# A change to a kernel

A Trainium2 kernel in Tile for eight cores. Each change is traced through the code before it is run; then its result is given, and at the end why.

## The inputs

From the reference program:

~~~python
kernel_name = 'mk_macaron_d1_jaxref_r4_8cde1e'
~~~

The reference program's inputs, by name, type and shape, before any split over the cores:

~~~text
L0_attn_x: bfloat16 [2, 2048, 256]
L0_attn_in_proj_w: bfloat16 [1024, 256]
L0_attn_conv_w: bfloat16 [512, 4]
L0_attn_conv_b: bfloat16 [512]
L0_attn_x_proj_w: bfloat16 [96, 512]
L0_attn_dt_proj_w: bfloat16 [512, 64]
L0_attn_dt_proj_b: bfloat16 [512]
L0_attn_A_log: bfloat16 [512, 16]
L0_attn_D: bfloat16 [512]
L0_attn_out_proj_w: bfloat16 [256, 512]
L0_attn_c_fc_w: bfloat16 [512, 256]
L0_attn_c_proj_w: bfloat16 [256, 512]
L0_ffn_gate_w: bfloat16 [8, 256]
L0_ffn_gate_b: bfloat16 [8]
L0_ffn_W1: bfloat16 [8, 256, 1024]
L0_ffn_b1: bfloat16 [8, 1024]
L0_ffn_W2: bfloat16 [8, 1024, 256]
L0_ffn_b2: bfloat16 [8, 256]
~~~

## The kernel

This version passes the check below. Lines that stand in the diff are not repeated here, as marked.

~~~python
from contextlib import ExitStack, contextmanager
# ... lines 2 to 7 stand in the diff
    tile_mesh_reducescatter_device,
)
BF = mybir.dt.bfloat16
F32 = mybir.dt.float32
U32 = mybir.dt.uint32
I32 = mybir.dt.int32
ALU = mybir.AluOpType
AF = mybir.ActivationFunctionType
AX = mybir.AxisListType
G8 = [list(range(8))]
CAP = 640
NH = 10
RMS_EPS = 1.1920928955078125e-07
def input_shard_spec():
    q = ("core_b", "hbm")
    a = ("core_a", "core_b", "hbm")
    return {
        "L0_attn_x": ("core_a", q, None),
        "L0_ffn_W1": (a, None, None),
        "L0_ffn_b1": (a, None),
        "L0_ffn_W2": (a, None, None),
        "L0_ffn_b2": (a, None),
        "L0_attn_conv_w": (q, None),
        "L0_attn_conv_b": (q,),
        "L0_attn_x_proj_w": (None, q),
        "L0_attn_dt_proj_w": (q, None),
        "L0_attn_dt_proj_b": (q,),
        "L0_attn_A_log": (q, None),
        "L0_attn_D": (q,),
    }
class K:
    def __init__(self, tc, ins, outs, es):
        self.tc, self.nc, self.ins, self.out = tc, tc.nc, ins, outs[0]
        self.cst = es.enter_context(tc.sbuf_pool(name="cst", bufs=1))
        self.keep = es.enter_context(tc.sbuf_pool(name="keep", bufs=1))
        self.st = es.enter_context(tc.sbuf_pool(name="st", bufs=3))
        self.dr = es.enter_context(tc.tile_pool(name="dr", bufs=1, space=bass.MemoryType.DRAM))
        self.pa = es.enter_context(tc.psum_pool(name="pa", bufs=4))
        self.pb = es.enter_context(tc.psum_pool(name="pb", bufs=4))
        self.nt = 0
    def ps(self, shape, dt=F32, pool=None):
        self.nt += 1
        if pool is None:
            return self.pa.tile(shape, dt, name=f"psa{self.nt}", tag="a")
        return pool.tile(shape, dt, name=f"psb{self.nt}", tag="b")
    def setup(self):
        nc, ins, c = self.nc, self.ins, self.cst
        self.pid = nc.partition_id()
        self.b4 = (self.pid // 4) * 4
        self.q = self.pid % 4
        self.xin = c.tile([128, 4, 256], BF, name="xin")
        nc.sync.dma_start(out=self.xin[:], in_=ins["L0_attn_x"][0].rearrange("(k p) d -> p k d", p=128))
        self.gw = c.tile([8, 256], BF, name="gw")
        nc.scalar.dma_start(out=self.gw[:], in_=ins["L0_ffn_gate_w"][:, :])
        self.gbb = c.tile([1, 8], BF, name="gbb")
        nc.scalar.dma_start(out=self.gbb[:], in_=ins["L0_ffn_gate_b"][:].unsqueeze(0))
        self.W1 = c.tile([128, 2, 1024], BF, name="W1")
        nc.sync.dma_start(out=self.W1[:], in_=ins["L0_ffn_W1"][0].rearrange("(k p) f -> p k f", p=128))
        self.W2 = c.tile([128, 8, 256], BF, name="W2")
        nc.sync.dma_start(out=self.W2[:], in_=ins["L0_ffn_W2"][0].rearrange("(k p) d -> p k d", p=128))
        self.b1b = c.tile([8, 128], BF, name="b1b")
        nc.scalar.dma_start(out=self.b1b[:], in_=ins["L0_ffn_b1"][0].rearrange("(k p) -> k p", p=128))
        self.b2 = c.tile([1, 256], BF, name="b2")
        nc.scalar.dma_start(out=self.b2[:], in_=ins["L0_ffn_b2"][:, :])
        self.idf = c.tile([128, 128], F32, name="idf")
        nc.gpsimd.memset(self.idf[:], 1.0)
        nc.gpsimd.affine_select(out=self.idf[:], in_=self.idf[:], pattern=[[-1, 128]], compare_op=ALU.is_equal,
                                fill=0.0, base=0, channel_multiplier=1)
        self.idb = c.tile([128, 128], BF, name="idb")
        nc.vector.tensor_copy(self.idb[:], self.idf[:])
        self.eps = c.tile([128, 2], F32, name="eps")
        nc.vector.memset(self.eps[:, 0:1], 1e-5)
        nc.vector.memset(self.eps[:, 1:2], RMS_EPS)
        self.ones = c.tile([128, 128], BF, name="ones")
        nc.vector.memset(self.ones[:], 1.0)
        self.onesf = c.tile([1, 128], F32, name="onesf")
        nc.vector.memset(self.onesf[:], 1.0)
        self.U = c.tile([128, 128], BF, name="U")
        nc.gpsimd.affine_select(out=self.U[:], in_=self.ones[:], pattern=[[1, 128]], compare_op=ALU.is_ge,
                                fill=0.0, base=0, channel_multiplier=-1)
        io = c.tile([128, 128], I32, name="io_i")
        nc.gpsimd.iota(io[:], pattern=[[1, 128]], base=0, channel_multiplier=0)
        self.iof = c.tile([128, 128], F32, name="iof")
        nc.vector.tensor_copy(self.iof[:], io[:])
        iop = c.tile([128, 1], I32, name="iop_i")
        nc.gpsimd.iota(iop[:], pattern=[[0, 1]], base=0, channel_multiplier=1)
        self.iop = c.tile([128, 1], F32, name="iop")
        nc.vector.tensor_copy(self.iop[:], iop[:])
        self.ecol = c.tile([128, 1], F32, name="ecol")
# ... lines 97 to 110 stand in the diff
        self.gwT = c.tile([128, 2, 8], F32, name="gwT")
        p = self.ps([128, 2, 8])
        for k in range(2):
            nc.tensor.transpose(p[:, k, :], gwf[:, k * 128:(k + 1) * 128], self.idf[0:8, 0:8])
        nc.vector.tensor_copy(self.gwT[:], p[:])
        self.gb = c.tile([1, 8], F32, name="gb")
        nc.vector.tensor_copy(self.gb[:], self.gbb[:])
        b1f = c.tile([8, 128], F32, name="b1f")
        nc.vector.tensor_copy(b1f[:], self.b1b[:])
        p = self.ps([128, 8])
        nc.tensor.transpose(p[:], b1f[:], self.idf[0:8, 0:8])
        self.b1 = c.tile([128, 8], F32, name="b1")
        nc.vector.tensor_copy(self.b1[:], p[:])
    def tr(self, dst, srcs, ev):
        nc = self.nc
        n, w = len(srcs), srcs[0].shape[0]
        rows = srcs[0].shape[1]
        p = self.ps([rows, n, w], BF)
        for i, s in enumerate(srcs):
            nc.tensor.transpose(p[:, i, :], s, self.idb[0:w, 0:w])
        if ev == "v":
            nc.vector.tensor_copy(dst, p[:])
        else:
            nc.scalar.copy(dst, p[:])
    def setup_mamba(self):
        nc, ins, c = self.nc, self.ins, self.cst
        ld = nc.sync
        winx = c.tile([128, 256], BF, name="winx")
        ld.dma_start(out=winx[:], in_=ins["L0_attn_in_proj_w"][bass.ds(self.q * 128, 128), :])
        winz = c.tile([128, 256], BF, name="winz")
        ld.dma_start(out=winz[:], in_=ins["L0_attn_in_proj_w"][bass.ds(self.q * 128 + 512, 128), :])
        small = c.tile([128, 4 + 1 + 1 + 16 + 1], BF, name="small")
        with nc.allow_non_contiguous_dma("small vectors"):
            ld.dma_start(out=small[:, 0:4], in_=ins["L0_attn_conv_w"][:, :])
            ld.dma_start(out=small[:, 4:5], in_=ins["L0_attn_conv_b"][:].unsqueeze(1))
            ld.dma_start(out=small[:, 5:6], in_=ins["L0_attn_dt_proj_b"][:].unsqueeze(1))
            ld.dma_start(out=small[:, 6:22], in_=ins["L0_attn_A_log"][:, :])
            ld.dma_start(out=small[:, 22:23], in_=ins["L0_attn_D"][:].unsqueeze(1))
        xpw = c.tile([96, 128], BF, name="xpw")
        ld.dma_start(out=xpw[:], in_=ins["L0_attn_x_proj_w"][:, :])
        dtw = c.tile([128, 64], BF, name="dtw")
        ld.dma_start(out=dtw[:], in_=ins["L0_attn_dt_proj_w"][:, :])
        wo = c.tile([128, 2, 512], BF, name="wo")
        ld.dma_start(out=wo[:], in_=ins["L0_attn_out_proj_w"].rearrange("(k p) e -> p k e", p=128))
        cf = c.tile([128, 4, 256], BF, name="cf")
        ld.dma_start(out=cf[:], in_=ins["L0_attn_c_fc_w"].rearrange("(k p) d -> p k d", p=128))
        cp = c.tile([128, 2, 512], BF, name="cp")
        ld.dma_start(out=cp[:], in_=ins["L0_attn_c_proj_w"].rearrange("(k p) e -> p k e", p=128))
        sm = c.tile([128, 23], F32, name="sm")
        nc.vector.tensor_copy(sm[:], small[:])
        self.conv_b, self.dt_b = sm[:, 4:5], sm[:, 5:6]
        self.A = c.tile([128, 16], F32, name="A")
        nc.scalar.activation(self.A[:], sm[:, 6:22], AF.Exp)
        nc.vector.tensor_scalar(self.A[:], self.A[:], -1.0, None, ALU.mult)
        self.diagD = c.tile([128, 128], BF, name="diagD")
        nc.vector.tensor_scalar(self.diagD[:], self.idf[:], sm[:, 22:23], None, ALU.mult)
        wk4 = c.tile([128, 4, 256], BF, name="wk4")
        for k in range(4):
            nc.vector.tensor_scalar(wk4[:, k, :], winx[:], sm[:, k:k + 1], None, ALU.mult)
        self.WkT = c.tile([128, 4, 2, 128], BF, name="WkT")
        for k in range(4):
            self.tr(self.WkT[:, k], [wk4[:, k, 0:128], wk4[:, k, 128:256]], "v")
        self.WzT = c.tile([128, 2, 128], BF, name="WzT")
        self.tr(self.WzT[:], [winz[:, 0:128], winz[:, 128:256]], "v")
        self.xpT = c.tile([128, 1, 96], BF, name="xpT")
        self.tr(self.xpT[:], [xpw[:]], "v")
        self.dtT = c.tile([64, 1, 128], BF, name="dtT")
        self.tr(self.dtT[:], [dtw[:]], "v")
        self.woT = c.tile([128, 4, 256], BF, name="woT")
        self.cfT = c.tile([128, 2, 512], BF, name="cfT")
        self.cpT = c.tile([128, 4, 256], BF, name="cpT")
        for j in range(4):
            self.tr(self.woT[:, j].rearrange("p (a b) -> p a b", a=2),
                    [wo[:, k, j * 128:(j + 1) * 128] for k in range(2)], "s")
            self.tr(self.cpT[:, j].rearrange("p (a b) -> p a b", a=2),
                    [cp[:, k, j * 128:(j + 1) * 128] for k in range(2)], "s")
        for k in range(2):
# ... lines 188 to 193 stand in the diff
        mv = self.st.tile([128, 4, 2], F32, name=f"{name}_mv", tag="bnmv")
        for k in range(4):
            nc.vector.bn_stats(st[:, k, :], x[:, k, :])
            nc.vector.bn_aggr(mv[:, k, :], st[:, k, :])
        return mv
    def rsqrt(self, out, v, e):
# ... lines 200 to 210 stand in the diff
        nc = self.nc
        mv = self.stats(x, name)
        ms = self.st.tile([128, 4, 1], F32, name=f"{name}_ms", tag="ms")
        nc.vector.tensor_tensor(ms[:], mv[:, :, 0:1], mv[:, :, 0:1], ALU.mult)
        nc.vector.tensor_tensor(ms[:], ms[:], mv[:, :, 1:2], ALU.add)
        rs = self.st.tile([128, 4, 1], F32, name=f"{name}_rs", tag="rs")
        self.rsqrt(rs, ms[:], 1)
        for k in range(4):
            nc.vector.tensor_scalar(out[:, k, :], x[:, k, :], rs[:, k, :], None, ALU.mult)
    @contextmanager
    def scope(self, name, **pools):
        old = {k: getattr(self, k, None) for k in pools}
        with ExitStack() as es:
            for k, n in pools.items():
                setattr(self, k, es.enter_context(self.tc.sbuf_pool(name=f"{name}_{k}", bufs=n, reuse_waits="tile")))
# ... lines 226 to 244 stand in the diff
            for t in range(4):
                nc.tensor.transpose(p[:, t * 128:(t + 1) * 128], xnf[:, t, k * 128:(k + 1) * 128], self.idf[:])
            nc.scalar.copy(xT[:, k, :], p[:])
        lp = self.ps([128, 4, 8])
        for t in range(4):
            for k in range(2):
                nc.tensor.matmul(lp[:, t, :], xT[:, k, t * 128:(t + 1) * 128], self.gwT[:, k, :],
                                 start=(k == 0), stop=False)
            nc.tensor.matmul(lp[:, t, :], self.onesf[:], self.gb[:], start=False, stop=True)
        lg = wk.tile([128, 4, 8], F32, name=f"lg{li}", tag="lg")
        nc.vector.tensor_copy(lg[:], lp[:])
        srt = wk.tile([128, 4, 8], F32, name=f"srt{li}", tag="srt")
        idx = wk.tile([128, 4, 8], U32, name=f"idx{li}", tag="idx")
        for t in range(4):
            nc.vector.max(srt[:, t, :], lg[:, t, :])
            nc.vector.max_index(idx[:, t, :], srt[:, t, :], lg[:, t, :])
        ex = wk.tile([128, 4, 8], F32, name=f"ex{li}", tag="ex")
        nc.vector.tensor_tensor(ex[:], srt[:], srt[:, :, 0:1].to_broadcast([128, 4, 8]), ALU.subtract)
        nc.scalar.activation(ex[:], ex[:], AF.Exp)
        z = wk.tile([128, 4, 1], F32, name=f"z{li}", tag="z")
        nc.vector.reduce_sum(z[:], ex[:], axis=AX.X)
# ... lines 266 to 280 stand in the diff
        nc.tensor.matmul(tot[:], self.ones[:], Mv, start=True, stop=True)
        tots = wk.tile([128, 2, 32], F32, name=f"tots{li}", tag="tots")
        nc.vector.tensor_copy(tots[:].rearrange("p c g -> p (c g)"), tot[:])
        inc = wk.tile([128, 2, 32], F32, name=f"inc{li}", tag="inc")
        for c in range(2):
            nc.vector.tensor_tensor_scan(inc[:, c, :], tots[:, c, :], tots[:, c, :], 0.0, ALU.add, ALU.bypass)
        pos = wk.tile([128, 2, 32], F32, name=f"pos{li}", tag="pos")
        nc.vector.tensor_tensor(inc[:], inc[:], tots[:], ALU.subtract)
        nc.vector.scalar_tensor_tensor(pos[:].rearrange("p c g -> p (c g)"), cs[:], -1.0,
                                       inc[:].rearrange("p c g -> p (c g)"), ALU.add, ALU.add)
        keep = wk.tile([128, 2, 32], F32, name=f"keep{li}", tag="keep")
        nc.vector.scalar_tensor_tensor(keep[:], pos[:], float(CAP), M[:], ALU.is_lt, ALU.mult)
        sl = wk.tile([128, 2, 32], F32, name=f"sl{li}", tag="sl")
        for c in range(2):
            nc.vector.scalar_tensor_tensor(sl[:, c, :], pos[:, c, :], float(1 + c * CAP), keep[:, c, :],
                                           ALU.add, ALU.mult)
        slot = wk.tile([128, 32], F32, name=f"slot{li}", tag="slot")
        nc.vector.scalar_tensor_tensor(slot[:], sl[:, 0, :], -1.0, sl[:, 1, :], ALU.add, ALU.add)
        pr = wk.tile([128, 2, 32], F32, name=f"pr{li}", tag="pr")
        nc.vector.tensor_tensor(pr[:], rav[:, :, 2:4].rearrange("p g c -> p c g"), keep[:], ALU.mult)
        prob = wk.tile([128, 32], F32, name=f"prob{li}", tag="prob")
        nc.vector.tensor_tensor(prob[:], pr[:, 0, :], pr[:, 1, :], ALU.add)
        ge = wk.tile([128, 32, NH + 1], F32, name=f"ge{li}", tag="ge")
        nc.vector.memset(ge[:, :, NH:NH + 1], 0.0)
        nc.vector.tensor_tensor(ge[:, :, 0:NH], slot[:].unsqueeze(2).to_broadcast([128, 32, NH]),
                                self.h128[:].unsqueeze(1).to_broadcast([128, 32, NH]), ALU.is_ge)
        oh = wk.tile([128, 32, NH], F32, name=f"oh{li}", tag="oh")
        nc.vector.tensor_tensor(oh[:], ge[:, :, 0:NH], ge[:, :, 1:NH + 1], ALU.subtract)
        nh = wk.tile([128, 32], F32, name=f"nh{li}", tag="nh")
# ... lines 310 to 341 stand in the diff
            for s in range(2):
                h = ch * 2 + s
                nc.gpsimd.indirect_dma_start(out=xg[:, s, :], out_offset=None, in_=xd[:, :],
                                             in_offset=bass.IndirectOffsetOnAxis(ap=gi[:, h:h + 1], axis=0))
            p = self.ps([128, 2, 2, 128], BF)
            for k in range(2):
                for s in range(2):
                    nc.tensor.transpose(p[:, k, s, :], xg[:, s, k * 128:(k + 1) * 128], self.idb[:])
            nc.vector.tensor_copy(XT[:], p[:].rearrange("p k s c -> p k (s c)"))
            hm = rot.tile([128, 8, 256], BF, name=f"hm{li}_{ch}", tag="hm")
            for f in range(8):
                p = self.ps([128, 256], pool=self.pb)
                for k in range(2):
                    nc.tensor.matmul(p[:], self.W1[:, k, f * 128:(f + 1) * 128], XT[:, k, :],
                                     start=(k == 0), stop=(k == 1))
                if f % 2 == 0:
                    nc.scalar.activation(hm[:, f, :], p[:], AF.Relu, bias=self.b1[:, f:f + 1])
                else:
                    nc.vector.tensor_scalar(hm[:, f, :], p[:], self.b1[:, f:f + 1], 0.0, ALU.add, ALU.max)
            for s in range(2):
                h = ch * 2 + s
                p = self.ps([128, 256])
                for f in range(8):
                    nc.tensor.matmul(p[:], hm[:, f, s * 128:(s + 1) * 128], self.W2[:, f, :],
# ... lines 366 to 396 stand in the diff
                    [xm[:, t, k * 128:(k + 1) * 128] for t in range(4)], "s" if k else "v")
# ... lines 398 to 404 stand in the diff
                sh = 3 - k
                c0 = sh if tb == 0 else 0
                for kb in range(2):
                    nc.tensor.matmul(p[:, c0:512], self.WkT[:, k, kb, :],
# ... lines 409 to 475 stand in the diff
            for j in range(4):
                nc.tensor.matmul(p[:], yrf[:, bass.ds(base + (j * 512 + t * 128), 128)], self.woT[:, j, :],
                                 start=(j == 0), stop=(j == 3))
            nc.vector.tensor_tensor(x2[:, t, :], x2[:, t, :], p[:], ALU.add)
    def mlp(self, x3):
        with self.scope("mlp", wk=1, rot=3):
# ... lines 482 to 488 stand in the diff
            self.tr(hT[:, k].rearrange("p (a b) -> p a b", a=4),
                    [hn[:, t, k * 128:(k + 1) * 128] for t in range(4)], "s" if k else "v")
        hd = wk.tile([128, 4, 512], BF, name="hd")
        for e in range(4):
            p = self.ps([128, 512])
            for k in range(2):
                nc.tensor.matmul(p[:], self.cfT[:, k, e * 128:(e + 1) * 128], hT[:, k, :],
                                 start=(k == 0), stop=(k == 1))
            r = rot.tile([128, 512], F32, name=f"mr{e}", tag="spm")
            nc.scalar.activation(r[:], p[:], AF.Relu)
            nc.vector.tensor_tensor(hd[:, e, :], r[:], r[:], ALU.mult)
        for t in range(4):
            p = self.ps([128, 256])
            for e in range(4):
                nc.tensor.matmul(p[:], hd[:, e, t * 128:(t + 1) * 128], self.cpT[:, e, :],
                                 start=(e == 0), stop=(e == 3))
# ... lines 505 to 523 stand in the diff
        ov = self.out[:, :, :].flatten_outer_dims().rearrange("(r k p) d -> p (r k) d", p=128, k=4)
        nc.sync.dma_start(out=ov, in_=xa[:].rearrange("p r (k d) -> p (r k) d", k=4))
def kernel(tc, ins, outs):
    with ExitStack() as es:
        K(tc, ins, outs, es).run()
~~~

## The check

Each version is built for the chip and then run in the instruction-level simulator with its race detector on. The run must end, and the outputs must be finite and agree with the reference within bounds. A version can fail by a data race, a semaphore race, a deadlock, NaN or inf, wrong values, a read of memory that it has not written, or a refusal by the build. The simulator fills memory that was never written with NaN and refuses most reads of bytes that still belong to an earlier tile. Tile gives a tile its slot at its first write; tiles of one tag take their slots in the order in which the code first writes them, while other ready work may be reordered; a deadlock over slots is found when the kernel is built.

## Change 1, to the kernel above

~~~diff
--- before.py
+++ after.py
@@ -2,6 +2,7 @@
 import concourse.bass as bass
 import concourse.tile as tile
 from concourse import mybir
+from concourse.ap import dram_disjoint_views
 from concourse.kernels.custom_comms.mesh import (
     tile_mesh_allgather_device,
     tile_mesh_alltoall_device,
@@ -97,14 +98,13 @@
         nc.vector.tensor_copy(self.ecol[:], self.iof[:, bass.ds(self.pid, 1)])
         self.h128 = c.tile([128, NH], F32, name="h128")
         nc.vector.tensor_scalar(self.h128[:], self.iof[:, 0:NH], 128.0, None, ALU.mult)
+        self.m32 = c.tile([128, 32], F32, name="m32")
+        nc.vector.reduce_sum(self.m32[:], self.idf[:].rearrange("p (j t) -> p t j", j=4), axis=AX.X)
         self.zero = c.tile([128, 2048], BF, name="zero")
         nc.vector.memset(self.zero[:], 0.0)
         self.part = []
         for i in range(2):
             d = self.dr.tile([4096, 256], BF, name=f"part{i}")
-            dv = d[:, :].rearrange("(p r) d -> p (r d)", p=128)
-            for j in range(4):
-                nc.sync.dma_start(out=dv[:, j * 2048:(j + 1) * 2048], in_=self.zero[:])
             self.part.append(d)
         gwf = c.tile([8, 256], F32, name="gwf")
         nc.vector.tensor_copy(gwf[:], self.gw[:])
@@ -188,6 +188,16 @@
             self.tr(self.cfT[:, k].rearrange("p (a b) -> p a b", a=4),
                     [cf[:, j, k * 128:(k + 1) * 128] for j in range(4)], "s")
         self.sel = self.idb[0:96, 64:96]
+    def after(self, inst, *others):
+        for o in others:
+            self.tc.add_manual_dep(
+                inst.ins, o.ins.name,
+                mybir.DependencyInfo(mybir.DependencyClass.Sync, mybir.DependencyReason.DATA),
+                reason="start order")
+    def zero_part(self, li, *others):
+        dv = self.part[li][:, :].rearrange("(p r) d -> p (r d)", p=128)
+        for j in range(4):
+            self.after(self.nc.sync.dma_start(out=dv[:, j * 2048:(j + 1) * 2048], in_=self.zero[:]), *others)
     def stats(self, x, name):
         nc = self.nc
         st = self.st.tile([128, 4, 6], F32, name=f"{name}_st", tag="bnst")
@@ -200,11 +210,24 @@
         nc = self.nc
         nc.scalar.activation(out[:], v, AF.Ln, bias=self.eps[:, e:e + 1])
         nc.scalar.activation(out[:], out[:], AF.Exp, scale=-0.5)
-    def layernorm(self, out, x, name, out2=None):
+    def layernorm(self, out, x, name, out2=None, rms2=False):
         nc = self.nc
         mv = self.stats(x, name)
         rs = self.st.tile([128, 4, 1], F32, name=f"{name}_rs", tag="rs")
         self.rsqrt(rs, mv[:, :, 1:2], 0)
+        if out2 is not None:
+            r2 = rs
+            if rms2:
+                ms = self.st.tile([128, 4, 1], F32, name=f"{name}_ms", tag="ms")
+                nc.vector.tensor_tensor(ms[:], rs[:], rs[:], ALU.mult)
+                nc.vector.tensor_tensor(ms[:], ms[:], mv[:, :, 1:2], ALU.mult)
+                r2 = self.st.tile([128, 4, 1], F32, name=f"{name}_r2", tag="r2")
+                self.rsqrt(r2, ms[:], 1)
+                nc.vector.tensor_tensor(r2[:], r2[:], rs[:], ALU.mult)
+            nm = self.st.tile([128, 4, 1], F32, name=f"{name}_nm", tag="nm")
+            nc.vector.scalar_tensor_tensor(nm[:], mv[:, :, 0:1], -1.0, r2[:], ALU.mult, ALU.mult)
+            for k in range(4):
+                nc.scalar.activation(out2[:, k, :], x[:, k, :], AF.Identity, bias=nm[:, k, :], scale=r2[:, k, :])
         for k in range(4):
             nc.vector.tensor_scalar(out[:, k, :], x[:, k, :], mv[:, k, 0:1], rs[:, k, :], ALU.subtract, ALU.mult)
     def rmsnorm(self, out, x, name):
@@ -226,19 +249,15 @@
             yield
         for k, v in old.items():
             setattr(self, k, v)
-    def moe(self, x, li):
-        ym = self.keep.tile([128, 4, 256], BF, name=f"ym{li}", tag="ym")
+    def moe(self, x, li, out):
         with self.scope(f"moe{li}", wk=1, rot=3):
-            self.moe_body(x, li, ym)
-        return ym
-    def moe_body(self, x, li, ym):
+            self.moe_body(x, li, out)
+    def moe_body(self, x, li, out):
         nc, tc, wk, rot = self.nc, self.tc, self.wk, self.rot
         xnf = wk.tile([128, 4, 256], F32, name=f"xnf{li}", tag="xnf")
-        self.layernorm(xnf, x, f"m{li}")
         xnb = wk.tile([128, 4, 256], BF, name=f"xnb{li}", tag="xnb")
-        nc.gpsimd.tensor_copy(xnb[:], xnf[:])
+        self.layernorm(xnf, x, f"m{li}", out2=xnb)
         xd = self.dr.tile([4096, 256], BF, name=f"xd{li}")
-        tile_mesh_allgather_device(tc, xd[:, :], xnb[:], "R p k d -> S (R k p) d", replica_groups=G8)
         xT = wk.tile([128, 2, 512], F32, name=f"xT{li}", tag="xT")
         for k in range(2):
             p = self.ps([128, 512])
@@ -266,15 +285,24 @@
         nc.vector.reciprocal(z[:], z[:])
         rt = wk.tile([128, 4, 4], F32, name=f"rt{li}", tag="rt")
         nc.vector.tensor_copy(rt[:, :, 0:2], idx[:, :, 0:2])
-        nc.vector.tensor_tensor(rt[:, :, 2:4], ex[:, :, 0:2], z[:].to_broadcast([128, 4, 2]), ALU.mult)
+        rt_i = nc.vector.tensor_tensor(rt[:, :, 2:4], ex[:, :, 0:2], z[:].to_broadcast([128, 4, 2]), ALU.mult)
         ra = wk.tile([128, 8, 16], F32, name=f"ra{li}", tag="ra")
-        tile_mesh_allgather_device(tc, ra[:], rt[:].rearrange("p a b -> p (a b)"), "R p c -> S p R c",
-                                   replica_groups=G8)
+        with tc.collective(replica_groups=G8, shared_outs=[ra[:], xd[:, :]], sems=2) as cc:
+            n0 = cc.remote_dma_broadcast_einops(ra[:], rt[:].rearrange("p a b -> p (a b)"), remote_sem=cc.sems[0],
+                                                repeat="R p c -> S p R c")
+            n1 = cc.remote_dma_broadcast_einops(xd[:, :], xnb[:], remote_sem=cc.sems[1],
+                                                repeat="R p k d -> S (R k p) d")
+            cc.wait_inc(cc.sems[0], n0, acquire=[ra[:]])
+            cc.wait_inc(cc.sems[1], n1, acquire=[xd[:, :]])
         rav = ra[:].rearrange("p r (k c) -> p (r k) c", c=4)
         M = wk.tile([128, 2, 32], BF, name=f"M{li}", tag="M")
         for c in range(2):
-            nc.vector.tensor_scalar(M[:, c, :], rav[:, :, c], self.ecol[:], None, ALU.is_equal)
+            m_i = nc.vector.tensor_scalar(M[:, c, :], rav[:, :, c], self.ecol[:], None, ALU.is_equal)
+            if c == 0:
+                self.gate_i = m_i
         Mv = M[:].rearrange("p c g -> p (c g)")
+        if li == 0:
+            self.zero_part(0, self.gate_i)
         cs = self.ps([128, 64])
         nc.tensor.matmul(cs[:], self.U[:], Mv, start=True, stop=True)
         tot = self.ps([128, 64])
@@ -310,32 +338,32 @@
         nc.vector.reduce_sum(nh[:], ge[:, :, 1:NH], axis=AX.X)
         lo = wk.tile([128, 32], F32, name=f"lo{li}", tag="lo")
         nc.vector.scalar_tensor_tensor(lo[:], nh[:], -128.0, slot[:], ALU.mult, ALU.add)
-        R = wk.tile([128, 32, 4, NH], BF, name=f"R{li}", tag="R")
-        nc.vector.tensor_copy(R[:, :, 0, :], oh[:])
-        nc.vector.tensor_scalar(R[:, :, 1, :], oh[:], self.iop[:], None, ALU.mult)
-        nc.vector.tensor_tensor(R[:, :, 2, :], oh[:], self.iof[:, 0:32].unsqueeze(2).to_broadcast([128, 32, NH]),
+        R = wk.tile([128, 32, 3, NH], BF, name=f"R{li}", tag="R")
+        nc.gpsimd.tensor_scalar(R[:, :, 0, :], oh[:], self.iop[:], None, ALU.mult)
+        nc.gpsimd.tensor_tensor(R[:, :, 1, :], oh[:], self.iof[:, 1:33].unsqueeze(2).to_broadcast([128, 32, NH]),
                                 ALU.mult)
-        nc.vector.tensor_tensor(R[:, :, 3, :], oh[:], prob[:].unsqueeze(2).to_broadcast([128, 32, NH]), ALU.mult)
-        ohl = wk.tile([128, 32, 128], BF, name=f"ohl{li}", tag="b8")
+        nc.gpsimd.tensor_tensor(R[:, :, 2, :], oh[:], prob[:].unsqueeze(2).to_broadcast([128, 32, NH]), ALU.mult)
+        ohl = wk.tile([128, 32, 128], BF, name=f"ohl{li}", tag="ohl")
         for s in range(4):
             nc.vector.tensor_tensor(ohl[:, s * 8:(s + 1) * 8, :],
                                     lo[:, s * 8:(s + 1) * 8].unsqueeze(2).to_broadcast([128, 8, 128]),
                                     self.iof[:].unsqueeze(1).to_broadcast([128, 8, 128]), ALU.is_equal)
-        inv = self.ps([128, 4, NH])
+        inv = self.ps([128, 3, NH])
         for g in range(32):
             nc.tensor.matmul(inv[:].rearrange("p a b -> p (a b)"), ohl[:, g, :],
                              R[:, g].rearrange("p a b -> p (a b)"), start=(g == 0), stop=(g == 31))
-        sv = wk.tile([128, 4, NH], F32, name=f"sv{li}", tag="sv")
+        sv = wk.tile([128, 3, NH], F32, name=f"sv{li}", tag="sv")
         nc.vector.tensor_copy(sv[:], inv[:])
         tokf = wk.tile([128, NH], F32, name=f"tokf{li}", tag="tokf")
-        nc.vector.scalar_tensor_tensor(tokf[:], sv[:, 2, :], 128.0, sv[:, 1, :], ALU.mult, ALU.add)
+        nc.vector.scalar_tensor_tensor(tokf[:], sv[:, 1, :], 128.0, sv[:, 0, :], ALU.mult, ALU.add)
         gi = wk.tile([128, NH], U32, name=f"gi{li}", tag="gi")
-        nc.vector.tensor_copy(gi[:], tokf[:])
-        nc.vector.scalar_tensor_tensor(tokf[:], sv[:, 0, :], -8192.0, tokf[:], ALU.mult, ALU.add)
-        nc.vector.tensor_scalar(tokf[:], tokf[:], 8192.0, None, ALU.add)
+        nc.vector.tensor_scalar(gi[:], tokf[:], -128.0, 0.0, ALU.add, ALU.max)
+        emp = wk.tile([128, NH], F32, name=f"emp{li}", tag="emp")
+        nc.vector.tensor_scalar(emp[:], tokf[:], 128.0, 16384.0, ALU.is_lt, ALU.mult)
         si = wk.tile([128, NH], U32, name=f"si{li}", tag="si")
-        nc.vector.tensor_copy(si[:], tokf[:])
+        nc.vector.scalar_tensor_tensor(si[:], tokf[:], -128.0, emp[:], ALU.add, ALU.max)
         part = self.part[li]
+        views = dram_disjoint_views(part[:, :], NH)
         for ch in range(NH // 2):
             XT = rot.tile([128, 2, 256], BF, name=f"XT{li}_{ch}", tag="XT")
             xg = rot.tile([128, 2, 256], BF, name=f"xg{li}_{ch}", tag="xg")
@@ -366,31 +394,45 @@
                                      start=(f == 0), stop=False)
                 nc.tensor.matmul(p[:], self.ones[0:1, :], self.b2[:], start=False, stop=True)
                 yb = rot.tile([128, 256], BF, name=f"yb{li}_{h}", tag="yb")
-                nc.vector.tensor_scalar(yb[:], p[:], sv[:, 3, h:h + 1], None, ALU.mult)
-                nc.gpsimd.indirect_dma_start(out=part[:, :],
+                nc.vector.tensor_scalar(yb[:], p[:], sv[:, 2, h:h + 1], None, ALU.mult)
+                nc.gpsimd.indirect_dma_start(out=views[h],
                                              out_offset=bass.IndirectOffsetOnAxis(ap=si[:, h:h + 1], axis=0),
                                              in_=yb[:], in_offset=None, bounds_check=4095, oob_is_err=False)
-        tile_mesh_reducescatter_device(tc, ym[:], part[:, :], "R (S k p) d -> S p k d",
-                                       sizes=dict(S=8, k=4, p=128), replica_groups=G8)
-    def mamba(self, x2):
+        rcv = [wk.tile([128, 8, 2, 256], BF, name=f"rcv{li}_{i}") for i in range(2)]
+        pv = part[:, :].rearrange("(s k p) d -> s k p d", s=8, k=4)
+        with tc.collective(replica_groups=G8, shared_outs=[r[:] for r in rcv], sems=2) as cc:
+            inc = [cc.remote_dma_broadcast_einops(rcv[i][:], pv[:, 2 * i:2 * i + 2], remote_sem=cc.sems[i],
+                                                  rearrange="R S k p d -> S p R k d") for i in range(2)]
+            for i in range(2):
+                cc.wait_inc(cc.sems[i], inc[i], acquire=[rcv[i][:]])
+        for i in range(2):
+            p = self.ps([128, 512], pool=self.pb)
+            for r in range(8):
+                nc.tensor.matmul(p[:], self.idb[:], rcv[i][:, r].rearrange("p k d -> p (k d)"),
+                                 start=(r == 0), stop=(r == 7))
+            nc.vector.scalar_tensor_tensor(out[:, 2 * i:2 * i + 2, :].rearrange("p k d -> p (k d)"), p[:], 0.5,
+                                           x[:, 2 * i:2 * i + 2, :].rearrange("p k d -> p (k d)"),
+                                           ALU.mult, ALU.add)
+    def mamba(self, x1, x2):
         with self.scope("mb", wk=1):
             wk = self.wk
             self.u = wk.tile([128, 2048], BF, name="u")
             self.zs = wk.tile([128, 2048], BF, name="zs")
             self.dt = wk.tile([128, 2048], F32, name="dt")
-            self.dtu = wk.tile([128, 2048], BF, name="dtu")
-            self.bcd = self.dr.tile([32, 2048], BF, name="bcd")
-            self.yp = [self.ps([128, 512], pool=self.pb) for _ in range(4)]
+            self.BT = wk.tile([128, 2, 8, 16], F32, name="BT")
+            self.dtuT = wk.tile([128, 2, 8, 128], BF, name="dtuT")
+            self.cd = [self.dr.tile([16, 1024], BF, name=f"cd{i}") for i in range(2)]
             with self.scope("mbf", wk=1, rot=3):
-                self.mamba_front(x2)
-            with self.scope("mbs", wk=1, rot=3):
-                self.mamba_scan(x2)
-    def mamba_front(self, x2):
+                self.mamba_front(x1, x2)
+            with self.scope("mbs", wk=1, rot=3, rot2=2):
+                self.mamba_scan()
+                self.mamba_back(x2)
+    def mamba_front(self, x1, x2):
         nc, tc, wk, rot = self.nc, self.tc, self.wk, self.rot
-        u, zs, dt, dtu, bcd = self.u, self.zs, self.dt, self.dtu, self.bcd
+        u, zs, dt = self.u, self.zs, self.dt
         base = self.b4 * 512
-        xm = wk.tile([128, 4, 256], BF, name="xm", tag="xnb")
-        self.rmsnorm(xm, x2, "xm")
+        xm = wk.tile([128, 4, 256], BF, name="xm")
+        self.layernorm(x2, x1, "xm", out2=xm, rms2=True)
         xmT = wk.tile([128, 2, 512], BF, name="xmT")
         for k in range(2):
             self.tr(xmT[:, k].rearrange("p (a b) -> p a b", a=4),
@@ -398,7 +440,10 @@
         ev = wk.tile([128, 2, 8, 512], BF, name="ev")
         tile_mesh_allgather_device(tc, ev[:], xmT[:], "R p k t -> S p k R t", replica_groups=G8)
         evf = ev[:].rearrange("p k r t -> p k (r t)")
+        xdp = [wk.tile([96, 1024], BF, name=f"xdp{i}") for i in range(2)]
+        xda = [wk.tile([96, 8, 1024], BF, name=f"xda{i}") for i in range(2)]
         for tb in range(4):
+            cols = slice(tb * 512, (tb + 1) * 512)
             p = self.ps([128, 512])
             first = True
             for k in (3, 2, 1, 0):
@@ -409,67 +454,105 @@
                                      evf[:, kb, bass.ds(base + (tb * 512 + c0 - sh), 512 - c0)],
                                      start=first, stop=(k == 0 and kb == 1))
                     first = False
-            nc.scalar.activation(u[:, tb * 512:(tb + 1) * 512], p[:], AF.Silu, bias=self.conv_b)
+            i_u = nc.scalar.activation(u[:, cols], p[:], AF.Silu, bias=self.conv_b)
+            p = self.ps([96, 512])
+            nc.tensor.matmul(p[:], self.xpT[:, 0, :], u[:, cols], start=True, stop=True)
+            nc.vector.tensor_copy(xdp[tb // 2][:, (tb % 2) * 512:(tb % 2 + 1) * 512], p[:])
+        self.zero_part(1, i_u)
+        for tb in range(4):
             p = self.ps([128, 512])
             for kb in range(2):
                 nc.tensor.matmul(p[:], self.WzT[:, kb, :], evf[:, kb, bass.ds(base + tb * 512, 512)],
                                  start=(kb == 0), stop=(kb == 1))
             nc.scalar.activation(zs[:, tb * 512:(tb + 1) * 512], p[:], AF.Silu)
-        xdp = wk.tile([96, 2048], BF, name="xdp")
-        for tb in range(4):
-            p = self.ps([96, 512])
-            nc.tensor.matmul(p[:], self.xpT[:, 0, :], u[:, tb * 512:(tb + 1) * 512], start=True, stop=True)
-            nc.vector.tensor_copy(xdp[:, tb * 512:(tb + 1) * 512], p[:])
-        xda = wk.tile([96, 8, 2048], BF, name="xda")
-        tile_mesh_allgather_device(tc, xda[:], xdp[:], "R p t -> S p R t", replica_groups=G8)
-        xdf = xda[:].rearrange("p r t -> p (r t)")
-        bc = wk.tile([32, 2048], BF, name="bc")
-        for tb in range(4):
-            p = self.ps([32, 512])
-            for j in range(4):
-                nc.tensor.matmul(p[:], self.sel, xdf[:, bass.ds(base * 4 + (j * 2048 + tb * 512), 512)],
-                                 start=(j == 0), stop=(j == 3))
-            nc.scalar.copy(bc[:, tb * 512:(tb + 1) * 512], p[:])
-        nc.sync.dma_start(out=bcd[:, :], in_=bc[:])
-        for tb in range(4):
-            sl = slice(tb * 512, (tb + 1) * 512)
-            p = self.ps([128, 512])
-            for j in range(4):
-                nc.tensor.matmul(p[:], self.dtT[:, 0, :], xdf[0:64, bass.ds(base * 4 + (j * 2048 + tb * 512), 512)],
-                                 start=(j == 0), stop=(j == 3))
-            m = rot.tile([128, 512], F32, name=f"spm{tb}", tag="spm")
-            nc.vector.tensor_scalar(m[:], p[:], self.dt_b, 30.0, ALU.add, ALU.min)
-            nc.scalar.activation(m[:], m[:], AF.Exp)
-            nc.scalar.activation(m[:], m[:], AF.Ln, bias=1.0)
-            nc.vector.scalar_tensor_tensor(dt[:, sl], p[:], self.dt_b, m[:], ALU.add, ALU.max)
-            nc.vector.tensor_tensor(dtu[:, sl], dt[:, sl], u[:, sl], ALU.mult)
-    def mamba_scan(self, x2):
-        nc, tc, wk, rot = self.nc, self.tc, self.wk, self.rot
-        u, zs, dt, dtu, bcd, yp = self.u, self.zs, self.dt, self.dtu, self.bcd, self.yp
+        with tc.collective(replica_groups=G8, shared_outs=[x[:] for x in xda], sems=2) as cc:
+            inc = [cc.remote_dma_broadcast_einops(xda[i][:], xdp[i][:], remote_sem=cc.sems[i],
+                                                  repeat="R p t -> S p R t") for i in range(2)]
+            for i in range(2):
+                cc.wait_inc(cc.sems[i], inc[i], acquire=[xda[i][:]])
+        nc.scalar.preload_act_table_set("natural_log_exp_and_others")
+        b1k = self.b4 * 1024
+        for hf in range(2):
+            xf = xda[hf][:].rearrange("p r t -> p (r t)")
+            for t2 in range(2):
+                sl = slice(hf * 1024 + t2 * 512, hf * 1024 + (t2 + 1) * 512)
+                p = self.ps([128, 512])
+                for j in range(4):
+                    nc.tensor.matmul(p[:], self.dtT[:, 0, :], xf[0:64, bass.ds(b1k + (j * 1024 + t2 * 512), 512)],
+                                     start=(j == 0), stop=(j == 3))
+                m = rot.tile([128, 512], F32, name=f"spm{hf}{t2}", tag="spm")
+                nc.vector.tensor_scalar(m[:], p[:], self.dt_b, 30.0, ALU.add, ALU.min)
+                nc.scalar.activation(m[:], m[:], AF.Exp)
+                nc.scalar.activation(m[:], m[:], AF.Ln, bias=1.0)
+                nc.vector.scalar_tensor_tensor(dt[:, sl], p[:], self.dt_b, m[:], ALU.add, ALU.max)
+                dtu = rot.tile([128, 512], BF, name=f"dtu{hf}{t2}", tag="dtu")
+                nc.vector.tensor_tensor(dtu[:], dt[:, sl], u[:, sl], ALU.mult)
+                self.tr(self.dtuT[:, hf, t2 * 4:(t2 + 1) * 4, :], [dtu[:, c * 128:(c + 1) * 128] for c in range(4)], "s")
+            p = self.ps([128, 8, 16])
+            for c in range(8):
+                for j in range(4):
+                    nc.tensor.matmul(p[:, c, :], xf[:, bass.ds(b1k + (j * 1024 + c * 128), 128)],
+                                     self.idb[0:96, 64:80], start=(j == 0), stop=(j == 3))
+            nc.vector.tensor_copy(self.BT[:, hf], p[:])
+            cr = rot.tile([16, 1024], BF, name=f"cr{hf}", tag="cr")
+            for t2 in range(2):
+                p = self.ps([16, 512])
+                for j in range(4):
+                    nc.tensor.matmul(p[:], self.idb[0:96, 80:96],
+                                     xf[:, bass.ds(b1k + (j * 1024 + t2 * 512), 512)],
+                                     start=(j == 0), stop=(j == 3))
+                nc.vector.tensor_copy(cr[:, t2 * 512:(t2 + 1) * 512], p[:])
+            nc.sync.dma_start(out=self.cd[hf][:, :], in_=cr[:])
+    def mamba_scan(self):
+        nc, tc, wk, rot, rot2 = self.nc, self.tc, self.wk, self.rot, self.rot2
+        u, zs, dt = self.u, self.zs, self.dt
+        H = wk.tile([128, 2, 16, 1024], BF, name="H")
+        ys = self.ys = wk.tile([128, 8, 512], BF, name="ys")
+        n = 0
+        for hf in range(2):
+            t0 = hf * 1024
+            yp = [self.ps([128, 512], pool=self.pb) for _ in range(2)]
+            for t2 in range(2):
+                nc.tensor.matmul(yp[t2][:], self.diagD[:], u[:, t0 + t2 * 512:t0 + (t2 + 1) * 512],
+                                 start=True, stop=False)
+            for sg in range(4):
+                Cb = rot2.tile([128, 4, 1024], BF, name=f"Cb{hf}{sg}", tag="Cb")
+                nc.sync.dma_start(out=Cb[:], in_=self.cd[hf][4 * sg:4 * sg + 4, :].unsqueeze(0)
+                                  .to_broadcast([128, 4, 1024]))
+                D = rot2.tile([128, 8, 4, 32], BF, name=f"D{hf}{sg}", tag="D")
+                (nc.vector if hf + sg == 0 else nc.gpsimd).tensor_tensor(
+                    D[:], self.m32[:].unsqueeze(1).unsqueeze(1).to_broadcast([128, 8, 4, 32]),
+                    self.BT[:, hf, :, 4 * sg:4 * sg + 4].unsqueeze(3).to_broadcast([128, 8, 4, 32]), ALU.mult)
+                dB = rot2.tile([128, 4, 8, 4, 32], BF, name=f"dB{hf}{sg}", tag="dB")
+                for cq in range(2):
+                    for j in range(4):
+                        p = self.ps([128, 4, 4, 32])
+                        for c in range(4):
+                            nc.tensor.matmul(p[:, c], self.dtuT[32 * j:32 * j + 32, hf, cq * 4 + c, :],
+                                             D[32 * j:32 * j + 32, cq * 4 + c, :, :], start=True, stop=True,
+                                             tile_position=(32 * j, 0))
+                        nc.scalar.copy(dB[:, :, cq * 4:cq * 4 + 4, j, :], p[:].rearrange("p c s t -> p s c t"))
+                for si in range(4):
+                    s = sg * 4 + si
+                    dA = rot.tile([128, 1024], F32, name=f"dA{hf}_{s}", tag="dA")
+                    nc.scalar.activation(dA[:], dt[:, t0:t0 + 1024], AF.Exp, scale=self.A[:, s:s + 1])
+                    nc.vector.tensor_tensor_scan(H[:, hf, s, :], dA[:],
+                                                 dB[:, si].rearrange("p c j t -> p (c j t)"),
+                                                 H[:, 0, s, 1023:1024] if hf else 0.0, ALU.mult, ALU.add)
+                    g = rot.tile([128, 1024], BF, name=f"g{hf}_{s}", tag="g")
+                    (nc.vector if s % 8 == 7 else nc.gpsimd).tensor_tensor(g[:], H[:, hf, s, :], Cb[:, si, :], ALU.mult)
+                    for t2 in range(2):
+                        nc.tensor.matmul(yp[t2][:], self.idb[:], g[:, t2 * 512:(t2 + 1) * 512],
+                                         start=False, stop=(s == 15))
+            for t2 in range(2):
+                tb = hf * 2 + t2
+                nc.vector.tensor_tensor(ys[:, tb, :], yp[t2][:], zs[:, tb * 512:(tb + 1) * 512], ALU.mult)
+                nc.vector.tensor_copy(ys[:, 4 + tb, :], ys[:, tb, :])
+    def mamba_back(self, x2):
+        nc, tc, wk = self.nc, self.tc, self.wk
         base = self.b4 * 512
-        for tb in range(4):
-            nc.tensor.matmul(yp[tb][:], self.diagD[:], u[:, tb * 512:(tb + 1) * 512], start=True, stop=False)
-        for s in range(16):
-            Bb = rot.tile([128, 2048], BF, name=f"Bb{s}", tag="Bb")
-            nc.sync.dma_start(out=Bb[:], in_=bcd[s:s + 1, :].to_broadcast([128, 2048]))
-            Cb = rot.tile([128, 2048], BF, name=f"Cb{s}", tag="Cb")
-            nc.sync.dma_start(out=Cb[:], in_=bcd[16 + s:17 + s, :].to_broadcast([128, 2048]))
-            dA = rot.tile([128, 2048], F32, name=f"dA{s}", tag="dA")
-            nc.scalar.activation(dA[:], dt[:], AF.Exp, scale=self.A[:, s:s + 1])
-            dB = rot.tile([128, 2048], BF, name=f"dB{s}", tag="dB")
-            nc.vector.tensor_tensor(dB[:], dtu[:], Bb[:], ALU.mult)
-            h = rot.tile([128, 2048], BF, name=f"h{s}", tag="h")
-            nc.vector.tensor_tensor_scan(h[:], dA[:], dB[:], 0.0, ALU.mult, ALU.add)
-            g = rot.tile([128, 2048], BF, name=f"g{s}", tag="g")
-            nc.gpsimd.tensor_tensor(g[:], h[:], Cb[:], ALU.mult)
-            for tb in range(4):
-                nc.tensor.matmul(yp[tb][:], self.idb[:], g[:, tb * 512:(tb + 1) * 512], start=False, stop=(s == 15))
-        ys = wk.tile([128, 8, 512], BF, name="ys")
-        for tb in range(4):
-            nc.vector.tensor_tensor(ys[:, tb, :], yp[tb][:], zs[:, tb * 512:(tb + 1) * 512], ALU.mult)
-        nc.gpsimd.tensor_copy(ys[:, 4:8, :], ys[:, 0:4, :])
-        yr = wk.tile([128, 8, 512], BF, name="yr", tag="b8")
-        tile_mesh_alltoall_device(tc, yr[:], ys[:], replica_groups=G8)
+        yr = wk.tile([128, 8, 512], BF, name="yr")
+        tile_mesh_alltoall_device(tc, yr[:], self.ys[:], replica_groups=G8)
         yrf = yr[:].rearrange("p r t -> p (r t)")
         for t in range(4):
             p = self.ps([128, 256])
@@ -482,7 +565,7 @@
             self.mlp_body(x3)
     def mlp_body(self, x3):
         nc, wk, rot = self.nc, self.wk, self.rot
-        hn = wk.tile([128, 4, 256], BF, name="hn", tag="xnb")
+        hn = wk.tile([128, 4, 256], BF, name="hn")
         self.rmsnorm(hn, x3, "hn")
         hT = wk.tile([128, 2, 512], BF, name="hT")
         for k in range(2):
@@ -505,19 +588,17 @@
             nc.vector.tensor_tensor(x3[:, t, :], x3[:, t, :], p[:], ALU.add)
     def run(self):
         nc, tc = self.nc, self.tc
+        nc.scalar.preload_act_table_set("natural_log_exp_and_others")
         self.setup()
-        y = self.moe(self.xin, 0)
+        x1 = self.keep.tile([128, 4, 256], F32, name="x1")
+        self.moe(self.xin, 0, x1)
         self.setup_mamba()
-        x1 = self.keep.tile([128, 4, 256], F32, name="x1")
-        nc.vector.scalar_tensor_tensor(x1[:], y[:], 0.5, self.xin[:], ALU.mult, ALU.add)
         x2 = self.keep.tile([128, 4, 256], F32, name="x2")
-        self.layernorm(x2, x1, "x2")
-        self.mamba(x2)
+        self.mamba(x1, x2)
         self.mlp(x2)
         nc.vector.tensor_tensor(x1[:], x1[:], x2[:], ALU.add)
-        y = self.moe(x1, 1)
         xo = self.keep.tile([128, 4, 256], BF, name="xo")
-        nc.vector.scalar_tensor_tensor(xo[:], y[:], 0.5, x1[:], ALU.mult, ALU.add)
+        self.moe(x1, 1, xo)
         xa = self.keep.tile([128, 8, 1024], BF, name="xa")
         tile_mesh_allgather_device(tc, xa[:], xo[:].rearrange("p k d -> p (k d)"), "R p c -> S p R c",
                                    replica_groups=G8)
~~~

### Trace

1. Hunks in order.
- Import of `dram_disjoint_views`.
- `setup`: new `m32` [128,32] F32; zero DMAs of `part` removed.
- New `after` and `zero_part`, the latter issuing 4 DMAs with manual edges.
- `layernorm`: `out2`, `rms2`, new st tags `r2`, `nm`.
- `moe`: writes `out` directly; `xnb` comes from ScalarE; both gathers sit in one collective with 2 semaphores; `R` has 3 planes; `gi`/`si` arithmetic is new; scatters go through `views[h]`; `rcv` is summed in PSUM tag `b`.
- `mamba`: `BT`, `dtuT`, `cd`; halves of 1024; `H`, `Cb`, `D`, `dB`; 32-row matmuls; `mamba_back` is split off.
- `run`: reordered, with table preloads.

2. Zeroing. Removing the `setup` loop removes the only writer of `part` zeros, so the question is whether both layers still get them. `self.zero_part(0, self.gate_i)` runs under `if li == 0` and `self.zero_part(1, i_u)` runs in `mamba_front`. The four pieces are 2048 columns each of an 8192-element row (4096*256/128), covering the tile. `gate_i` is set at c == 0, before its use; `i_u` is the last trip's activation. The `after` call passes `inst.ins, o.ins.name`, an edge to earlier instructions, so no cycle arises. Layer 0 zeros are traced before the scatters in `moe_body`, and layer 1 zeros in the mamba, before `moe(x1, 1, xo)`.

3. Scatters through `views[h]`. Are the ten truly disjoint? One core is one expert, and a token's first and second choices differ, so a token has at most one slot here. Slots within a choice are distinct ranks and the second choice is offset by 640. Two live slots thus never name one row. The write-after-zero order, and the order to the reading `pv`, depend on views being tracked as overlapping `part`. `views = dram_disjoint_views(part[:, :], NH)` is built from the tile's own access pattern; the helper's body is not printed.

4. Empty slots. `R[:, :, 1]` now uses `iof[:, 1:33]`, so a filled slot gives tokf = 128*(g+1)+p, between 128 and 4223. Empty gives 0. `gi` = max(tokf-128, 0): 0 for empty, 4095 at the top. `emp` = 16384 where tokf < 128; `si` = max(-128, 16384) = 16384, above `bounds_check=4095` with `oob_is_err=False`, so dropped. Filled: max(tok, 0) = tok. Values up to 128 are exact in BF. `sv[:, 2]` is now the probability and is what `yb` uses. The GpSimd operands `oh`, `iop`, `iof`, `prob` are in SBUF.

5. Layernorm. With `rms2`, the mean square after LN is rs*rs*var; r2 = rsqrt(that + eps)*rs; nm = -mean*r2; `out2` = x*r2 + nm, which is the RMS norm of the LN output. Without it, r2 = rs, giving LN. `x2` is then written from `x1`, a different tile. Scale and bias are [128,1] F32, allowed by ScalarE.

6. Collectives. Each has two semaphores, one per transfer, waited with its own n: `n0` on `sems[0]`, `n1` on `sems[1]`. `ra` and `xd` are acquired before `rav` and the gathers. For `rcv`, `pv[:, 2*i:2*i+2]` is [8,2,128,256], and the destination `S p R k d` is [128,8,2,256], matching. Sum over r in PSUM: 8 matmuls of 512 columns, one bank, start at r=0, stop at r=7. No semaphore is shared between two transfers.

7. `mamba_front` halves. tb=0 and 1 write `xdp[0]` columns 0 and 512; tb=2 and 3 write `xdp[1]`. `xda[i]` is [96,8,1024]; `b1k` = b4*1024; core 5 reads 4096 + j*1024 + t2*512, with maximum end 8192. B is transposed by `idb[0:96, 64:80]`: out [128,16] per c, four matmuls finished before the next c starts, so the next start clears bits of closed groups only. C uses columns 80:96 into `cr` and then `cd[hf]`.

8. dB. `m32[p,t]` is 1 where p%32 == t. D[p,c,s,t] is m32*B. A K=32 matmul at rows 32j gives dtu(time c*128+32j+t)*B. Output p[:, c] is 128 columns; 4 c make 512 F32, one bank. Does a bank see two row tiles at once? Each j takes a fresh `self.ps`, and a slot comes back only after `nc.scalar.copy(dB[...], p[:])`, which waited on the matmuls. The Trainium skill's page PSUM warns of row tiles sharing a bank; here they do not. `dB[:, si]` flattens (c j t) to 1024 in time order.

9. Scan. hf=0 starts from 0.0; hf=1 starts from `H[:, 0, s, 1023:1024]`, written by the s trip of hf=0. It is a bf16 [P,1] operand, which VectorE reads at its own dtype (the Trainium skill, VectorE). `H` has one plane per (hf, s), never overwritten. `yp`: two tiles of tag `b` per half, first by `diagD` with start, last stop at s=15. Two live of four slots; the next half takes the other two. `g` has 3 slots, consumed in order; `Cb`, `D`, `dB` have 2 each, consumed in sg order.

10. Space, in bytes.
- mb: 4096+4096+8192+1024+4096 = 21504.
- mbs wk: 65536+8192+8192 = 81920. rot: 3*(4096+2048) = 18432. rot2: 2*(8192+2048+8192) = 36864. Together 137216.
- cst from the printed tiles: about 39680. st: about 768. keep: 4096+4096+2048+16384 = 26624.

All together about 225800 bytes, or 220.5 KiB. That is below 224 KiB active but above 208 KiB, the size left after the descriptor scratch. Does everything count at once? `xo` is traced after the mamba scopes have closed, as is `xa`, 18432 bytes between them. Without these two the total is about 207400, under about 208 KiB. Whether keep reserves them throughout is not shown by the printed lines, so this remains an open risk of refusal.

11. Correction to step 10's weight: the front scope's 71 KiB is closed before mbs opens, so it does not add. The MoE scopes add 16 KiB of `rcv`, far below the scan scope.

12. Tail. `mamba_back` reads `self.ys`, whose 8 planes are written by VectorE before the exchange; planes 4 to 7 are copies of 0 to 3. `x2` was written in the front. The preload lines affect only table loads. `xo` is BF, written fully by i=0 and 1.

13. Weighing: no certain fault follows from the printed arithmetic, orders or shapes. The open possibilities are space (refusal), then ordering through the views. The riskiest new access is the scatter into `views[h]` over the freshly zeroed `part`, closed by views built from `part[:, :]` and by unique rows. The forecast is a pass, with the space total as the main doubt.

Verdict before the run: it passes the check (chance of passing: 66 in 100).

### Result

The version was refused by the build.

~~~text
ValueError: Not enough space for pool "mbs_rot2" with 36 kb per partition, max_allocated=0 in MemoryType.SB. There was 23.34375 kb per partition left
Pool allocated at kernel.py:282
~~~

## Trying a fix

Steps 10 and 11 found this fault: `keep` holds `xa` and `xo` from the start. Their 220.5 KiB less `mbs_rot2` leaves 23.5 KiB of 208, against 23.34375 printed and 36 wanted, so 12.65625 KiB are missing. Moving `xa` (16 KiB), needed only after the second `moe`, into a closing scope supplies them.

~~~diff
--- before.py
+++ after.py
@@ -600,9 +600,10 @@
         xo = self.keep.tile([128, 4, 256], BF, name="xo")
         self.moe(x1, 1, xo)
-        xa = self.keep.tile([128, 8, 1024], BF, name="xa")
-        tile_mesh_allgather_device(tc, xa[:], xo[:].rearrange("p k d -> p (k d)"), "R p c -> S p R c",
-                                   replica_groups=G8)
-        ov = self.out[:, :, :].flatten_outer_dims().rearrange("(r k p) d -> p (r k) d", p=128, k=4)
-        nc.sync.dma_start(out=ov, in_=xa[:].rearrange("p r (k d) -> p (r k) d", k=4))
+        with self.scope("fin", wk=1):
+            xa = self.wk.tile([128, 8, 1024], BF, name="xa")
+            tile_mesh_allgather_device(tc, xa[:], xo[:].rearrange("p k d -> p (k d)"), "R p c -> S p R c",
+                                       replica_groups=G8)
+            ov = self.out[:, :, :].flatten_outer_dims().rearrange("(r k p) d -> p (r k) d", p=128, k=4)
+            nc.sync.dma_start(out=ov, in_=xa[:].rearrange("p r (k d) -> p (r k) d", k=4))
 def kernel(tc, ins, outs):
     with ExitStack() as es:
~~~

Without `xa` in `keep`, 39.34375 KiB are left for the 36 KiB of `mbs_rot2`, a margin of 3.34 KiB. The new scope opens after the second `moe` scope has closed, so it fits. `xa` now lies on reused bytes while peers write it, as `ev` and `yr` already do through the same kind of helper. The main doubt is a later fault that the refusal hid, such as in the views or the scan. Chance of passing: 77 in 100.

The patched version stopped with an error in the simulator.

~~~text
concourse.bass_interp.WorkerFailure: Worker process crashed during simulation: 1 (exit code 1), 2 (exit code 1), 3 (exit code 1), 4 (exit code 1), 5 (exit code 1), 6 (exit code 1), 7 (exit code 1), 8 (exit code 1)
Worker 1 raised AssertionError: dram_disjoint_views violated on 'part0_163': p1 write StridedArrayDescriptor(base=0, dims=[(512, 4096), (2, 256), (1, 2)]) overlaps p0 write (inst I-435)
(The other workers' errors are in this exception's `raised`, and on stderr.)
~~~

### A second try, on top of the first

The space fault is gone: the build now ends, and a second fault that the refusal hid shows in the simulator. `dram_disjoint_views` is violated on `part0_163`: the write of `p1` covers base 0 and 4096 rows of 512 bytes, 256 elements of 2 bytes each, which is the whole tile, and overlaps the write of `p0`. Likely these are scatters through two of the ten `views`. Rows chosen by `si` are distinct among live slots, but the footprint reported is not those rows: it is all of `part`, so the promise of disjoint views does not hold. Change 1 set this off with `out=views[h]`. The scatters need the tile's own pattern, so that writes to it are ordered as before the change. Both layers use this one line.

~~~diff
--- before.py
+++ after.py
@@ -364,5 +364,4 @@
         nc.vector.scalar_tensor_tensor(si[:], tokf[:], -128.0, emp[:], ALU.add, ALU.max)
         part = self.part[li]
-        views = dram_disjoint_views(part[:, :], NH)
         for ch in range(NH // 2):
             XT = rot.tile([128, 2, 256], BF, name=f"XT{li}_{ch}", tag="XT")
@@ -396,5 +395,5 @@
                 yb = rot.tile([128, 256], BF, name=f"yb{li}_{h}", tag="yb")
                 nc.vector.tensor_scalar(yb[:], p[:], sv[:, 2, h:h + 1], None, ALU.mult)
-                nc.gpsimd.indirect_dma_start(out=views[h],
+                nc.gpsimd.indirect_dma_start(out=part[:, :],
                                              out_offset=bass.IndirectOffsetOnAxis(ap=si[:, h:h + 1], axis=0),
                                              in_=yb[:], in_offset=None, bounds_check=4095, oob_is_err=False)
~~~

With `out=part[:, :]`, as in the version that passed, no view remains for the checker to find violated. Each scatter overlaps the zero writes, the other scatters and the read through `pv`, so Tile orders them all. Space is unchanged, and no cycle arises, because the manual edges bind only the zero DMAs to earlier instructions. The mamba scan, the row tiles and the two-semaphore collectives have still not been seen to run through, which is the remaining doubt. Chance of passing: 80 in 100.

The patched version passed the check.

The last run confirms that both patches together pass the check; the patched version was not run on a chip. Moving `xa` cures the space fault. The first try says that steps 10 and 11 found this fault, but step 10 left it as an open risk and step 11 only lowered its weight. Returning the scatters to `part[:, :]` adds more order than their distinct live rows need, and gives up the overlap that the ten views allowed, a small part of the change. It answers the check by withdrawing the promise: the violation reported was one of recorded footprints, and no run showed two live scatters writing one row. The import of `dram_disjoint_views` is left unused. No run tested the other hunks alone.

## Why change 1 failed

The first deciding rule is that all pools open together must fit the SBUF. The Trainium skill's page SBUF gives about 208 KiB per partition usable after the descriptor scratch, and the build enforces the limit. Before the change, the scan kept each state in the rotating `h` tiles. Its `rot` pool took 84 KiB and `ys` with `yr` 16 KiB, 100 KiB in all, against 134 KiB now with `H`, `rot` and `rot2`. With the smaller scan, `xa` in `keep` did no harm.

The second rule, as the second run shows, is that a promise of disjoint DRAM views is tested against the footprint that the check records for a write. For a scatter with run-time rows that footprint was the whole tile, so row numbers that happen to differ do not support the promise. Before the change every scatter named `part[:, :]` and promised nothing; Tile ordered the overlapping writes.

On a chip. The build refuses this version, so no program exists and nothing reaches a chip.

The trace in hindsight. Step 10 reached the deciding number and then argued it away, by leaving out `xo` and `xa` because they are "traced after the mamba scopes have closed". The printed code points the other way: `self.keep = es.enter_context(tc.sbuf_pool(name="keep", bufs=1))` opens in `__init__` and stays open for the whole kernel. With those 18432 bytes free, about 41.3 KiB would have been left, enough for 36. The full total of step 10 agrees with the message to within about 0.2 KiB, and the first patch, which moved only `xa`, ended the refusal.

Step 13 then ranked an excess of about 12.5 KiB as a mere doubt. Step 11 is right that the front scope does not add, but this did not answer the excess.

Step 3 asked whether the ten views are truly disjoint and answered with the rows. Those rows are distinct, but the second run shows that the check judged the writes by the whole tile. Step 13 named the views as a doubt about ordering and closed it by the same argument.

To carry over. When a change enlarges tiles in a nested scope, add up every pool open at that point, long-lived ones in full with tiles first written later, and compare with about 208 KiB per partition. Do not subtract a tile because of when it is traced. When a change declares writes disjoint, ask what footprint the check records for them: for a scatter with run-time rows it may be the whole tile, however distinct the rows are.
